# A change to a kernel

A Trainium2 kernel in raw Bass. Each change is traced through the code before it is run; then its result is given, and at the end why.

## The inputs

From the reference program:

~~~python
kernel_name = 'mk_decoder_preln_d1_seqx_r4_104d21'
~~~

The reference program's inputs, by name, type and shape:

~~~text
x: float32 [8, 512, 256]
ctx_1024: float32 [8, 512, 256]
mask_BxSxS2_ik1: int32 [8, 512, 512]
L0_attn_ln_g: float32 [256]
L0_attn_ln_b: float32 [256]
L0_attn_w_qkvb: float32 [256, 1024]
L0_attn_b_qkvb: float32 [1024]
L0_attn_w_out: float32 [256, 256]
L0_attn_b_out: float32 [256]
L0_xattn_gamma: float32 [256]
L0_xattn_beta: float32 [256]
L0_ffn_ln_g: float32 [256]
L0_ffn_ln_b: float32 [256]
L0_ffn_w1: float32 [1024, 256]
L0_ffn_w2: float32 [256, 1024]
~~~

## The kernel

This version passes the check below. Parts that the changes do not touch are left out, as marked.

~~~python
import math
from contextlib import ExitStack
import numpy as np
import concourse.bass as bass
from concourse import mybir
F32 = mybir.dt.float32
BF16 = mybir.dt.bfloat16
I32 = mybir.dt.int32
ALU = mybir.AluOpType
ACT = mybir.ActivationFunctionType
AX = mybir.AxisListType
P = 128
B, S, D = 8, 512, 256
NH, HD = 16, 16
NW = S // P
NT = B * NW
DC = D // P
FF = 1024
FC = FF // P
# ... lines 20 to 24 left out
SEG = 128
# ... lines 26 to 28 left out
ROUND = 12582912.0
BITS = 31
BLOCK = (18, 17)
SAMPLES, SAMPLE, SAMPLE_EVERY = (5, 8), 96, (96, 256)
# ... lines 33 to 35 left out
NB = NT // 4
# ... lines 37 to 40 left out
X_GROUPS = [(0, 2), (2, 8), (8, 14), (14, NCK)]
# ... lines 42 to 49 left out
def by_step(first):
    at = {}
    for q in range(len(GROUPS)):
        for k, n in enumerate(n for n in range(NT) if GROUP_OF[n] == q):
            at.setdefault(first[q] + k // 2, []).append(n)
# ... lines 55 to 70 left out
class Chain:
    def __init__(self, engine, sem):
        self.engine, self.sem, self.k = engine, sem, 0
    def issue(self, instruction):
        self.k += 1
        instruction.then_inc(self.sem, 1)
        return self.k
    def need(self, place):
        self.engine.wait_ge(self.sem, place)
    def __call__(self, instruction):
        self.need(self.issue(instruction))
    def restart(self):
        self.engine.sem_clear(self.sem)
        self.k = 0
def decoder(nc, x, ctx, mask, ln_g, ln_b, w_qkvb, b_qkvb, w_out, b_out, x_gamma, x_beta,
# ... lines 86 to 91 left out
    with ExitStack() as stack:
        def sb(name, shape, dt=F32):
            return stack.enter_context(nc.sbuf_tensor(name, shape, dt))
        def sem(name):
            return stack.enter_context(nc.semaphore(name))
# ... lines 97 to 110 left out
        w1q = sb("w1q", [P, FC, D], BF16)
# ... lines 112 to 136 left out
        wraw = [arena[:, k * 2 * FF:(k + 1) * 2 * FF].rearrange("p (c n) -> p c n", c=(FC, DC)[k]) for k in range(2)]
# ... lines 138 to 169 left out
        gT = take(NT * FF)
        g = gT.rearrange("p (n f) -> p n f", n=NT)
# ... lines 172 to 190 left out
        cand = take_work(NT * FF // SEG * 8)
# ... lines 192 to 194 left out
        gq = [t.bitcast(BF16) for t in (cand, cand2)]
        hq = [take_work(FF // 2).bitcast(BF16) for _ in range(2)]
        hqT = [take_work(FF // 2).bitcast(BF16) for _ in range(2)]
        spare = take_work(NT * FF // SEG * 2)
        kept, ranks, ones_b = spare[:, 0:256], spare[:, 256:320], spare[:, 320:384].bitcast(BF16)
        edge_marks = cand2.bitcast(mybir.dt.uint8)
        marks = [edge_marks[:, 4096 + 256 * e:4352 + 256 * e] for e in range(3)]
        w1t = take_work(DC * FF // 2).bitcast(BF16).rearrange("p (c n) -> p c n", c=DC)
        spare_at = [384]
        def a_few(n, dt=F32):
            spare_at[0] += n
            assert spare_at[0] <= NT * FF // SEG * 2
            return spare[:, spare_at[0] - n:spare_at[0]].bitcast(dt)
        counts, steps, bounds, tops = a_few(EDGES), a_few(EDGES + 1), a_few(3), a_few(8)
        chosen = a_few(3 * EDGES).rearrange("p (a n) -> p a n", a=3)
        edge_i = a_few(EDGES + 1, I32)
        edge = edge_i.bitcast(F32)
        shares = a_few(2, BF16)
        places, low_places, in_order = a_few(8), a_few(8), a_few(8)[0:1, :]
        at_place = a_few(16)[0:1, :].rearrange("p (a n) -> p a n", a=2)
        wanted, outside, guess, guess_f, passed, place, upper, quarter0 = (a_few(1) for _ in range(8))
        lower = [a_few(1) for _ in range(2)]
        quarter = [a_few(3) for _ in range(2)]
        trial = [a_few(3) for _ in range(2)]
        two, two_g = a_few(2), a_few(2)
        base3, fits, row3 = a_few(3), a_few(3), a_few(3)
        guess_i = a_few(1, I32)
        small = sb("small", [P, 28])
        at[0] = 0
        def few(n, dt=F32, rows=P):
            at[0] += n
            return small[0:rows, at[0] - n:at[0]].bitcast(dt)
        v_i = few(1, I32)
        c_i = few(1, I32)
        bits = [few(1, I32) for _ in range(2)]
        next_i = few(1, I32)
        drop_i = few(1, I32)
        keep_i = few(1, I32)
        cnt = few(1)
        acc = few(1)
        acc2 = few(2)
        row2b = few(2, rows=1)
        flag2 = few(2, I32)
        top2 = few(2)
        row2 = few(2, rows=1)
        lowv = few(1)
        amax = few(1)
        sq_s = few(2)
        deq = few(2)
        flag = few(2, I32)
        ps = [stack.enter_context(nc.psum_tensor(f"ps{k}", [P, 512], F32)) for k in range(4)]
        psG = stack.enter_context(nc.psum_tensor("psG", [P, 1024], F32))
        psX = stack.enter_context(nc.psum_tensor("psX", [P, 512], F32))
# ... lines 248 to 254 stand in the diff
             "consts dve pool_own tern_ready tern_T tern_out abs_ready abs_sum "
             "stat_ready biases_ready factors_ready rounded bounded x_sums").split()]
        w_in, vec_in, vec_T, vec_ready, wo_in, wraw_in, const_in = (
            sem(n) for n in "w_in vec_in vec_T vec_ready wo_in wraw_in const_in".split())
        x_in = [sem(f"x_in{k}") for k in range(len(X_GROUPS))]
        xs_in = [sem(f"xs_in{k}") for k in range(4)]
        (u_done, ut_ready, pre1, pre2, prod1, prod2, sexp_dve, kt_ready, rn_ready, k_ready, c_ready, x_done) = [
            sem(n) for n in ("u_done ut_ready pre1 pre2 prod1 prod2 sexp_dve kt_ready rn_ready k_ready c_ready "
                             "x_done").split()]
        (sexp_act, upd_out, ust_ready, kexp_ready, att_out, kraw_ready, oT_ready, dq_ready, beta_ready, nT_ready, qe_ready,
         xn_ready, xr_ready) = [sem(n) for n in (
             "sexp_act upd_out ust_ready kexp_ready att_out kraw_ready oT_ready dq_ready beta_ready nT_ready qe_ready "
             "xn_ready xr_ready").split()]
        (s_mm, uT_mm, g1_mm, g2_mm, ret_mm, rn_T, att_mm, k_mm, q_mm, beta_mm, n_mm, o_mm, w_mm, xn_T) = [
            sem(n) for n in ("s_mm uT_mm g1_mm g2_mm ret_mm rn_T att_mm k_mm q_mm beta_mm n_mm o_mm w_mm "
                             "xn_T").split()]
        att_masked, xb_ready, seeded, half_masked, pool_chain = (sem(n) for n in "att_masked xb_ready seeded half_masked pool_chain".split())
        ctx_in = [sem(f"ctx_in{k}") for k in range(4)]
        (ctx_T, ctxT_ready, q_ready, q_T, qT_ready, logit_mm, logit_ready, prob_ready,
         prob_T, probT_ready, pv_ready, y_ready) = [sem(n) for n in (
             "ctx_T ctxT_ready q_ready q_T qT_ready logit_mm logit_ready prob_ready "
             "prob_T probT_ready pv_ready y_ready").split()]
        (hq_ready, hq_T, hqT_ready, up_mm, act_own, gabs,
# ... lines 278 to 284 stand in the diff
             "h_ready h_last habs_ready cand_taken").split()]
        found = sem("found")
        part = [sem(f"part{k}") for k in range(2)]
        whole = [sem(f"whole{k}") for k in range(2)]
        slow_part = [sem(f"slow_part{k}") for k in range(2)]
        slow_whole = [sem(f"slow_whole{k}") for k in range(2)]
        slow_own = [sem(f"slow_own{k}") for k in range(2)]
        scale_ready = [sem(f"scale_ready{k}") for k in range(2)]
        C = 2
        block = stack.enter_context(nc.Block())
        def query_bank(n):
            return psG[:, 0:D]
        def logit_bank(n):
# ... lines 298 to 303 stand in the diff
        def flat(ap):
            return ap.rearrange("p a n -> p (a n)")
        def turned_norms_bank(m):
            return psS if m < 2 else ps[1]
        def wraw_piece(p):
            return flat(wraw[p // 4])[:, p % 4 * 512:p % 4 * 512 + 512]
        def load_x(engine, k, b):
            first, last = X_GROUPS[k]
            rows = x[b:b + 1, first * CT:last * CT, :].rearrange("a (n t) d -> t (a n) d", t=CT)
            engine.dma_start(xc[b * CT:(b + 1) * CT, first:last, :], rows).then_inc(x_in[k], 16)
        @block.sync
        def _(sp):
            for b in range(B // 2):
                load_x(sp, 0, b)
            for c in range(DC):
                sp.dma_start(wq_s[:, c, :], w_qkvb[c * P:(c + 1) * P, :]).then_inc(w_in, 16)
            for k in (1, 2):
                for b in range(B):
                    load_x(sp, k, b)
            sp.dma_start(wo_s, w_out.rearrange("(c p) n -> p c n", p=P)).then_inc(wo_in, 16)
            sp.dma_start(bb_s, everywhere(b_out)).then_inc(wo_in, 16)
            for b in range(B):
                load_x(sp, 3, b)
            sp.dma_start(wraw[0], w1.rearrange("(c p) n -> p c n", p=P)).then_inc(wraw_in, 16)
            sp.dma_start(wraw[1], w2.rearrange("(c p) n -> p c n", p=P)).then_inc(wraw_in, 16)
            def context(b):
                sp.dma_start(ctx_s[b % 4], ctx_v[:, b:b + 1].rearrange("p a k d -> p (a k) d")).then_inc(ctx_in[b % 4], 16)
                sp.dma_start(mask_s[b % 4], mask_v[:, b:b + 1].rearrange("p a w t -> p (a w) t")).then_inc(ctx_in[b % 4], 16)
            for j in range(NCK):
                w, c = j // 8, j % 8
                if j == 21:
                    sp.wait_ge(tern_ready, 8)
                    for b in range(2):
                        context(b)
                if j == NCK - 2:
                    sp.wait_ge(ret_mm, NCK)
                    for t, vec in ((xg_s, x_gamma), (xb_s, x_beta), (fg_s, f_g), (fb_s, f_b)):
                        sp.dma_start(t[:, :], everywhere(vec)).then_inc(const_in, 16)
                if j == NCK - 1:
                    sp.wait_ge(u_done, NCK)
                    context(2)
                sp.wait_ge(x_done, j + 1)
                for b in range(B):
                    sp.dma_start(xs[c * CT:(c + 1) * CT, w * B + b, :], xc[b * CT:(b + 1) * CT, j, :]).then_inc(xs_in[w], 16)
            sp.wait_ge(o_mm, NCK)
            context(3)
            for b in range(4, B):
# ... lines 351 to 359 left out
        def _(pool):
# ... lines 361 to 430 left out
            def attended_added(n):
                b, w = ORDER[n]
                i = w * B + b
                pool.wait_ge(yn_ready, n + 1)
# ... lines 435 to 457 left out
            def quantised(i):
                t = absb[i % 2][:, :]
                pool.wait_ge(hq_ready, i - 1)
                G.tensor_scalar(t, flat(y[:, 4 * i:4 * i + 4, :]), sq_s[:, 0:1], 127.0, ALU.mult, ALU.min).then_inc(hs_ready, 1)
                pool.wait_ge(hs_ready, i - 1)
                G.tensor_scalar(t, t, -128.0, ROUND, ALU.max, ALU.add).then_inc(hr_ready, 1)
            pool.wait_ge(hr_ready, 2)
            for i in range(2, NB):
                quantised(i)
        @block.scalar
        def _(act):
            A = nc.scalar
            def state(j):
                act.wait_ge(s_mm, j)
                for r in range(2, 4):
                    rows = slice(32 * r, 32 * r + 32)
                    for e in range(2):
                        cols = slice(32 * r + HD * e, 32 * r + HD * e + HD)
                        last = A.activation(sexp[rows, :, cols],
                                            psS[rows, :].rearrange("p (h n) -> p h n", n=32)[:, :, HD * e:HD * e + HD],
                                            ACT.Copy, scale=nparity[rows, e:e + 1])
# ... lines 479 to 484 left out
            def updates_turned(j):
                act.wait_ge(uT_mm, j + 1)
                act.wait_ge(o_mm, j)
                for e in range(2):
                    last = A.activation(ust[:, e, :].rearrange("p (h e d) -> p e h d", e=2, d=HD)[:, e],
                                        ps[0][:, 0:D].rearrange("p (h e d) -> p e h d", e=2, d=HD)[:, e], ACT.Copy)
# ... lines 491 to 499 left out
            def attention_out(j, r):
# ... lines 501 to 503 left out
                A.activation(attn[j % 2][:, r * 512:(r + 1) * 512], ps[(2, 0)[r % 2]][:, :], ACT.Copy).then_inc(att_out, 1)
            def keys(m):
                act.wait_ge(k_mm, m + 1)
                act.wait_ge(n_mm, m)
                for f in range(DC):
                    A.activation(kq[m % 4][:, f * P:(f + 1) * P], ps[1][:, f * P:(f + 1) * P], ACT.Identity,
                                 bias=bcol[:, DC + f:DC + f + 1])
                    last = A.activation(sq[:, f * P:(f + 1) * P], ps[1][:, f * P:(f + 1) * P], ACT.Square,
                                        bias=bcol[:, DC + f:DC + f + 1])
                last.then_inc(kraw_ready, 1)
            def outputs_turned(j):
                act.wait_ge(o_mm, j + 1)
                act.wait_ge(w_mm, j)
                A.activation(oT.rearrange("p (h t) -> p h t", t=CT),
                             psR[j % 2][:, :].rearrange("p (h k t) -> p h k t", k=2, t=CT)[:, :, 1], ACT.Copy, scale=-1.0).then_inc(oT_ready, 1)
            def queries(m):
                act.wait_ge(q_mm, m + 1)
                for f in range(DC):
                    last = A.activation(kq[m % 4][:, CW + f * P:CW + (f + 1) * P], ps[2][:, f * P:(f + 1) * P], ACT.Identity,
                                        bias=bcol[:, f:f + 1])
                last.then_inc(dq_ready, 1)
            def betas(m):
                act.wait_ge(beta_mm, m + 1)
                for f in range(DC):
                    last = A.activation(beta[m % 4][:, f * P:(f + 1) * P], ps[0][:, f * P:(f + 1) * P], ACT.Sigmoid,
                                        bias=bcol[:, 3 * DC + f:3 * DC + f + 1])
                last.then_inc(beta_ready, 1)
            def scaled_by_feature(m):
                act.wait_ge(xn_T, m + 1)
                for c in range(DC):
                    last = A.activation(nT[m % 4][:, c, :], ps[0][:, c * P:(c + 1) * P], ACT.Identity,
                                        bias=lnb_s[:, c:c + 1], scale=lng_s[:, c:c + 1])
                last.then_inc(nT_ready, 1)
            def queries_by_parity(j):
                act.wait_ge(att_mm, 4 * j)
                act.wait_ge(dq_ready, j + 1)
                for e in range(2):
                    last = A.activation(qe[:, :, e, :], kq[j % 4][:, CW:2 * CW].rearrange("p (f t) -> p f t", f=DC),
                                        ACT.Copy, scale=nparity[:, e:e + 1])
                last.then_inc(qe_ready, 1)
            def normed_x(i):
# ... lines 545 to 547 left out
                A.activation(xn[i % 2][:, :], xc[:, i, :], ACT.Identity,
                             bias=mean[:, i:i + 1], scale=scale1[:, i:i + 1]).then_inc(xn_ready, 1)
            def residual(j):
                act.wait_ge(xn_ready, j + 1)
                A.activation(xc[:, j, :], xc[:, j, :], ACT.Identity,
                             bias=shift1[:, j:j + 1], scale=rstd[:, j:j + 1]).then_inc(xr_ready, 1)
            x_moments = Chain(act, x_sums)
            def input_moments(k):
                first = X_GROUPS[3][0] + 2 * k
                if k == 0:
                    act.wait_ge(x_in[3], 16 * B)
                for i in range(first, first + 2):
# ... lines 560 to 563 left out
                x_moments(A.activation(mean[:, first:first + 2], mean[:, first:first + 2], ACT.Copy, scale=-1.0 / D))
                for i in range(first, first + 2):
# ... lines 566 to 575 left out
            def weights_rounded(p):
                act.wait_ge(factors_ready, 1)
                A.activation(wraw_piece(p), wraw_piece(p), ACT.Copy, scale=rgam[:, p // 4:p // 4 + 1],
# ... lines 579 to 595 left out
            def weights_turned(q):
                act.wait_ge(tern_T, q + 1)
                if q < 2:
                    A.activation(w1t[:, q, :], ps[q][:, :].bitcast(BF16), ACT.Copy).then_inc(tern_out, 1)
# ... lines 600 to 607 left out
            def row_means(w):
                act.wait_ge(act_own, (w + 1) * B)
                A.activation(qs[:, w * B:(w + 1) * B], s1[:, w * B:(w + 1) * B], ACT.Copy, scale=-1.0 / D).then_inc(means_known, 1)
# ... lines 611 to 646 left out
            def query(n):
# ... lines 648 to 652 left out
                A.activation(xn[n % 2][:, :], xs[:, i, :], ACT.Identity, bias=qs[:, i:i + 1],
                             scale=qr[:, i:i + 1]).then_inc(q_ready, 1)
            def query_turned(n):
# ... lines 656 to 658 left out
                A.activation(flat(nT[n % 2][:, :, :]), query_bank(n), ACT.Copy, scale=-1.0 / math.sqrt(D)).then_inc(qT_ready, 1)
            def softmax(n):
# ... lines 661 to 663 left out
                A.activation(prob[n % 2], logit[n % 2], ACT.Exp, bias=nmax[n % 4], scale=-1.0,
                             accum_out=psumr[n % 4]).then_inc(prob_ready, 1)
            def probabilities_turned(n):
# ... lines 667 to 669 left out
                A.activation(probT[n % 2], ps[prob_bank(n)][:, :], ACT.Copy).then_inc(probT_ready, 1)
            def attended_normed(n):
# ... lines 672 to 674 left out
                A.activation(y[:, i, :], y[:, i, :], ACT.Identity, bias=shift1[:, i:i + 1],
                             scale=rstd[:, i:i + 1]).then_inc(yn_ready, 1)
            def hidden_normed(n):
# ... lines 678 to 680 left out
                A.activation(y[:, i, :], xs[:, i, :], ACT.Identity, bias=shift1[:, i:i + 1],
                             scale=scale1[:, i:i + 1]).then_inc(hn_ready, 1)
# ... lines 683 to 699 left out
            A.activation(deq[:, 0:1], ones[:, 0:1], ACT.Sigmoid)
# ... lines 701 to 739 left out
                    early_work(j)
                    early_stats(j)
                if exists(j - 1):
                    outputs_turned(j - 1)
                if exists(m):
                    queries(m)
                    betas(m)
                    keys(m)
                if exists(m + 1):
                    scaled_by_feature(m + 1)
                if j == NCK - 1:
                    query(0)
                    query(1)
                    context_whole(0, 0)
                    context_whole(0, 1)
                    query_turned(0)
                    query_turned(1)
                    query(2)
            softmax(1)
            for n in range(STEPS):
                if n < NT:
                    probabilities_turned(n)
                if n + 3 < NT:
                    query(n + 3)
                if n in (4, 5):
                    context_piece(2, 2 * (n - 4))
                for k in NORMED_AT.get(n, ()):
                    attended_normed(k)
                for k in HIDDEN_AT.get(n, ()):
                    hidden_normed(k)
                for k in ABS_AT.get(n, ()):
                    hidden_abs(k)
                if n + 2 < NT:
                    softmax(n + 2)
                if n + 3 < NT:
                    query_turned(n + 3)
                if n in (4, 5):
                    context_piece(2, 2 * (n - 4) + 1)
                elif 6 <= n < NT - 6:
                    context_piece((n + 6) // 4, (n + 6) % 4)
            weights_turned(0)
            weights_turned(1)
            def quantised(i):
                act.wait_ge(hr_ready, i + 1)
                if i >= 2:
                    act.wait_ge(hq_T, i - 1)
                A.activation(hq[i % 2][:, :], absb[i % 2][:, :], ACT.Copy, bias=-ROUND).then_inc(hq_ready, 1)
# ... lines 787 to 798 stand in the diff
            turned(0)
            for i in range(NB):
                for f in range(FC):
                    gelu(i, f)
                    if f == 3 and i + 1 < NB:
                        turned(i + 1)
                if i + 2 < NB:
                    quantised(i + 2)
            weights_turned(2)
            weights_turned(3)
            act.wait_ge(picked, 2 * NT)
            act.wait_ge(found, 1)
            A.activation(two_g, two, ACT.Gelu, scale=deq[:, 0:1]).then_inc(cand_ready, 1)
            def scaled(u):
                A.activation(gT[:, u * FF:(u + 1) * FF], gT[:, u * FF:(u + 1) * FF], ACT.Copy,
                             scale=sq_s[:, 1:2], bias=ROUND).then_inc(gr_ready, 1)
            def quantised_gelu(u):
                act.wait_ge(gr_ready, on_act(u))
                if u >= 8:
                    act.wait_ge(down_mm, 4 * (u // 4 - 1))
                A.activation(gq[u // 4 % 2][:, u % 4 * FF:(u % 4 + 1) * FF], gT[:, u * FF:(u + 1) * FF], ACT.Copy,
                             bias=-ROUND).then_inc(ga_ready, 1)
            act.wait_ge(scale_ready[1], 1)
            for u in range(NT):
                if u not in SCALED_ON_DVE:
                    scaled(u)
                if u - 1 in ROUNDED_ON_ACT:
                    quantised_gelu(u - 1)
        @block.vector
        def _(v):
            V = nc.vector
            own = Chain(v, dve)
            v.sem_inc(out_ready, C)
            T = [t[:, 0:NT] for t in tmp]
            def seed(dst, t):
                own(V.tensor_scalar(dst.bitcast(I32), t.bitcast(I32), -0.5, SEED, ALU.mult, ALU.add))
            def cubic_step(dst, t, m):
                own(V.tensor_tensor(m, dst, dst, ALU.mult))
                own(V.tensor_tensor(m, m, t, ALU.mult))
                own(V.scalar_tensor_tensor(m, m, -10.0 / 3.0, m, ALU.add, ALU.mult))
                own(V.scalar_tensor_tensor(dst, m, 5.0, dst, ALU.add, ALU.mult))
            def newton_step(dst, t, m):
                own(V.tensor_tensor(m, dst, dst, ALU.mult))
                own(V.scalar_tensor_tensor(m, m, -0.5 * 0.375 ** 3, t, ALU.mult, ALU.mult))
                own(V.scalar_tensor_tensor(dst, m, 1.5 * 0.375, dst, ALU.add, ALU.mult))
            def rsqrt(dst, t, m):
                seed(dst, t)
# ... lines 846 to 865 left out
            def root_of(k):
                if k == 0:
                    return psY[:, 0:4].rearrange("p (e n) -> p e n", e=2)
# ... lines 869 to 902 left out
            def ternary_factors():
                v.wait_ge(abs_sum, 1)
                own(V.tensor_reduce(wsum[:, :], ps[1][:, 32:40].rearrange("p (k n) -> p k n", k=2), AX.X, ALU.add))
# ... lines 906 to 985 left out
            def near_products(m):
                v.wait_ge(g2_mm, m)
                for n, first in ((4, 1024), (2, 1536)):
                    key = kq[m % 4][:, 0:CW].rearrange("p (q t) -> p q t", t=2 * n)
                    V.tensor_tensor(PR[:, first:first + 16 * 8 * n].rearrange("p (q t s) -> p q t s", t=n, s=n),
# ... lines 991 to 1002 left out
            def key_norms(m):
# ... lines 1004 to 1006 left out
                squares, half = ps[1][:, 0:NH], ps[1][:, NH:2 * NH]
                own(V.tensor_scalar(squares, squares, -1.0, NORM_EPS * NORM_EPS, ALU.mult, ALU.max))
                own.issue(V.tensor_copy(ss, squares))
                own(V.tensor_scalar(half.bitcast(I32), squares.bitcast(I32), 1, None, ALU.logical_shift_right))
                own(V.tensor_scalar(root.bitcast(I32), half.bitcast(I32), -1.0, SEED, ALU.mult, ALU.add))
# ... lines 1012 to 1026 left out
            def x_added(j):
                v.wait_ge(w_mm, j + 1)
                v.wait_ge(xb_ready, j + 1)
                V.tensor_tensor(xc[:, j, :], xc[:, j, :], ps[2][:, 0:D], ALU.add).then_inc(x_done, 1)
# ... lines 1031 to 1091 left out
            def residual_stats(n):
# ... lines 1093 to 1096 left out
                else:
                    v.wait_ge(yn_ready, n + 1)
# ... lines 1099 to 1108 left out
            def hidden_largest(n):
                v.wait_ge(habs_ready, n + 1)
                for s in range(2):
                    last = V.max(cand[:, (2 * n + s) * 8:(2 * n + s) * 8 + 8], habs[n % 8][:, s * SEG:(s + 1) * SEG])
# ... lines 1113 to 1125 left out
            V.tensor_copy(columns[:, :], ps[2][:, 0:6 * DC]).then_inc(vec_ready, 1)
# ... lines 1127 to 1218 left out
            def largest(k, count, lo, chain, part_s, whole_s, pass_over):
# ... lines 1220 to 1222 left out
                def bit(r, k):
# ... lines 1224 to 1227 left out
                    chain(V.scalar_tensor_tensor(drop_i[:, :], psX[:, 0:1], float(count), bits[k][:, :],
# ... lines 1229 to 1239 left out
                chain(V.tensor_scalar(keep_i[:, :], psX[:, 0:1], float(lo), None, ALU.is_ge))
                pass_over("below")
                chain(V.tensor_copy(top2[:, 0:1], cnt[:, :]))
            def across(part_s, whole_s, n, chain):
                V.tensor_copy(acc2[:, :], top2[:, :]).then_inc(part_s, 1)
                v.wait_ge(whole_s, n)
                chain(V.tensor_reduce(row2[:, :], psX[0:1, 0:2 * P].rearrange("p (a n) -> p a n", a=2), AX.X, ALU.max))
                V.tensor_copy(row2b[:, :], row2[:, :]).then_inc(part_s, 1)
                v.wait_ge(whole_s, n + 1)
            def low_value(chain):
                chain(V.tensor_copy(lowv[:, :], psX[:, 0:1]))
                chain(V.copy_predicated(lowv[:, :], keep_i[:, :], v_i[:, :].bitcast(F32)))
            def narrowed(k, n_cand, hi, lo):
                values, n_kept = cand[:, 0:n_cand], n_cand // KEPT * 8
                c_f = c_i[:, :].bitcast(F32)
                for s in range(SAMPLES[k]):
                    first = s * SAMPLE_EVERY[k]
                    done = own.issue(V.max(ranks[:, 8 * s:8 * s + 8], cand[:, first:first + SAMPLE]))
# ... lines 1258 to 1268 left out
                own(V.tensor_scalar(guess, psX[:, 0:1], 1.0 / (P * SAMPLES[k]), None, ALU.mult))
# ... lines 1270 to 1277 left out
                total = psX[:, 0:EDGES]
# ... lines 1279 to 1295 left out
                for r in range(ROUNDS[k]):
# ... lines 1297 to 1322 left out
                    own(V.tensor_scalar(fits, psX[:, 0:3], wanted, None, ALU.is_ge, ALU.add, accum_out=passed))
# ... lines 1324 to 1331 left out
            def in_last_block(k, kept_k):
# ... lines 1333 to 1339 left out
                own.issue(V.tensor_scalar(place[0:1, :], psX[0:1, 3 * P:3 * P + 1], -1.0, wanted[0:1, :], ALU.mult, ALU.add))
                own.issue(V.max(in_order, psX[0:1, 0:2 * P]))
                own(V.tensor_reduce(row3[0:1, 2:3], psX[0:1, 2 * P:3 * P], AX.X, ALU.max))
# ... lines 1343 to 1346 left out
                own.issue(V.tensor_copy(v_i.bitcast(F32), psX[:, 0:1]))
                own(V.tensor_copy(lowv, psX[:, 1:2]))
            def at_found(k, kept_k, hi, lo):
# ... lines 1350 to 1355 left out
                own.issue(V.tensor_scalar(keep_i, psX[:, 3 * P:3 * P + 1], float(hi - lo), wanted, ALU.add, ALU.is_ge))
                V.tensor_reduce(row3[0:1, 0:2], psX[0:1, 0:2 * P].rearrange("p (a n) -> p a n", a=2), AX.X,
                                ALU.max).then_inc(part[k], 1)
                v.wait_ge(whole[k], 4 + ROUNDS[k])
                own(V.tensor_copy(two[:, 1:2], psX[:, 0:1]))
                V.copy_predicated(two[:, 1:2], keep_i, two[:, 0:1]).then_inc(found, 1)
                v.wait_ge(found, 1)
                own(V.tensor_tensor(flag[:, k:k + 1], psX[:, 1:2], two[:, 1:2], ALU.is_ge))
                v.wait_ge(cand_ready, 1)
                own.issue(V.tensor_copy(v_i.bitcast(F32), two_g[:, 0:1]))
                own(V.tensor_copy(lowv, two_g[:, 1:2]))
            def quantile(k, src, per_part, n_cand, negative_reach):
                lo, hi, wlo, whi = quantile_ranks(per_part * P)
                kept_k = narrowed(k, n_cand, hi, lo)
                if k == 0:
                    in_last_block(k, kept_k)
                    own(V.tensor_tensor(flag[:, k:k + 1], psX[:, 2:3], lowv[:, :], ALU.is_ge))
                else:
                    at_found(k, kept_k, hi, lo)
                V.scalar_tensor_tensor(flag2[:, k:k + 1], lowv[:, :], negative_reach, flag[:, k:k + 1],
                                       ALU.is_le, ALU.max).then_inc(part[k], 1)
                v.wait_ge(part[k], EDGES + 3 * ROUNDS[k] + 5)
                left_out = v.value_load(flag2[0:1, k:k + 1])
                with v.If(left_out > 0):
                    slow = Chain(v, slow_own[k])
                    n_chunk = per_part // FF
                    def in_all(what):
                        slow(V.memset(cnt[:, :], 0.0))
                        with v.Fori(0, n_chunk) as c:
                            slow.restart()
                            chunk = flat(src[:, bass.ds(c, 1), :])
                            slow(V.scalar_tensor_tensor(absb[0][:, :], chunk, -1.0, chunk, ALU.mult, ALU.max))
                            if what == "count":
                                slow(V.tensor_scalar(absb[1][:, :], absb[0][:, :], c_i[:, :].bitcast(F32), None,
                                                     ALU.is_ge, ALU.add, accum_out=acc[:, :]))
                                slow(V.tensor_tensor(cnt[:, :], cnt[:, :], acc[:, :], ALU.add))
                            else:
                                slow(V.scalar_tensor_tensor(absb[1][:, :], absb[0][:, :], c_i[:, :].bitcast(F32),
                                                            absb[0][:, :], ALU.is_lt, ALU.mult))
                                slow(V.tensor_reduce(acc[:, :], absb[1][:, :], AX.X, ALU.max))
                                slow(V.tensor_tensor(cnt[:, :], cnt[:, :], acc[:, :], ALU.max))
                        slow.restart()
                        if what == "count":
                            V.tensor_copy(acc2[:, 0:1], cnt[:, :]).then_inc(slow_part[k], 1)
                    largest(k, hi, lo, slow, slow_part[k], slow_whole[k], in_all)
                    across(slow_part[k], slow_whole[k], BITS + 2, slow)
                    low_value(slow)
                own(V.tensor_scalar(amax[:, :], v_i[:, :].bitcast(F32), whi, None, ALU.mult))
                own(V.scalar_tensor_tensor(amax[:, :], lowv[:, :], wlo, amax[:, :], ALU.mult, ALU.add))
                own(V.tensor_scalar(amax[:, :], amax[:, :], 1e-5, None, ALU.max))
                own(V.reciprocal(acc[:, :], amax[:, :]))
                own(V.tensor_scalar(sq_s[:, k:k + 1], acc[:, :], 127.0, None, ALU.mult))
                own(V.reciprocal(acc[:, :], sq_s[:, k:k + 1]))
                V.tensor_tensor(deq[:, k:k + 1], acc[:, :], gam[:, k:k + 1], ALU.mult).then_inc(scale_ready[k], 1)
                v.wait_ge(scale_ready[k], 1)
            h_chunks = y.rearrange("p (c a) d -> p c (a d)", a=FF // D)
            quantile(0, h_chunks, NT * D, NT * D // SEG * 8, -1.0)
            def quantised(i):
                t = absb[i % 2][:, :]
# ... lines 1415 to 1424 stand in the diff
            for i in range(NB):
                for f in range(FC):
                    largest_of(i * FC + f)
            v.wait_ge(picked, NT * 2)
            own.restart()
            quantile(1, g, NT * FF, NT * FF // SEG * 8, 0.1875)
            def clamped(u):
                t, q = gT[:, u * FF:(u + 1) * FF], gq[u // 4 % 2][:, u % 4 * FF:(u % 4 + 1) * FF]
                if u in ROUNDED_ON_ACT:
                    v.wait_ge(ga_ready, ROUNDED_ON_ACT.index(u) + 1)
                    V.tensor_scalar(q, q, 127.0, -128.0, ALU.min, ALU.max).then_inc(gd_ready, 1)
                    return
                if u in SCALED_ON_DVE:
                    own(V.tensor_scalar(t, t, sq_s[:, 1:2], ROUND, ALU.mult, ALU.add))
                else:
                    v.wait_ge(gr_ready, on_act(u))
                if u >= 8:
                    v.wait_ge(down_mm, 4 * (u // 4 - 1))
                own(V.tensor_scalar(q, t, ROUND + 127.0, -ROUND, ALU.min, ALU.add))
                V.tensor_scalar(q, q, -128.0, None, ALU.max).then_inc(gd_ready, 1)
            def added(n):
                v.wait_ge(down_mm, n + 1)
                xt = xs[:, n, :]
                V.scalar_tensor_tensor(xt, psO[n % 2], deq[:, 1:2], xt, ALU.mult, ALU.add).then_inc(out_ready, 1)
            own.restart()
            for u in (1, 0, 3, 2):
                clamped(u)
            for n in range(NT):
                if n + 4 < NT:
                    clamped(n + 4)
                added(n)
        @block.tensor
        def _(pe):
            M = nc.tensor
            def ternary_sums():
                pe.wait_ge(abs_ready, 8)
                pe.wait_ge(kraw_ready, 15)
                M.matmul(ps[1][:, 32:40], ones[:, :], wabs[:, :], start=True, stop=True).then_inc(abs_sum, 1)
            def weights_turned(q):
                if q == 0:
                    pe.wait_ge(tern_ready, 8)
                for r in range(8):
                    if q < 2:
                        bank, block = ps[q][:, :], w1q[:, r, q * P:(q + 1) * P]
                    else:
                        bank, block = psT[q - 2], w2q[:, r % 2, (4 * (q - 2) + r // 2) * P:(4 * (q - 2) + r // 2 + 1) * P]
                    last = M.transpose(bank.bitcast(BF16)[:, r * P:(r + 1) * P], block, ident_b[:, :])
                last.then_inc(tern_T, 1)
            def state(j):
                pe.wait_ge(ut_ready, j + 1)
                pe.wait_ge(kexp_ready, j + 1)
                for b in range(NH // 2):
                    last = M.matmul(psS[:, b * 64:b * 64 + 64], kexp[:, b, :], utm[:, b * 64:b * 64 + 64],
                                    start=j == 0 and b == 0, stop=True, skip_group_check=True)
                last.then_inc(s_mm, 1)
            def updates_turned(j):
# ... lines 1481 to 1484 left out
                for f in range(DC):
                    last = M.transpose(ps[0][:, f * P:(f + 1) * P], upd[:, f * P:(f + 1) * P], ident[:, :])
                last.then_inc(uT_mm, 1)
            def near_gram(m):
                pe.wait_ge(prod2, m + 1)
                pe.wait_ge(pre1, m + 1)
                M.matmul(psG[:, 0:512], block16[:, :], PR[:, 1024:1536], start=True, stop=True)
                M.matmul(psG[:, 512:896], block16[:, :], PR[:, 1536:1920], start=True, stop=True).then_inc(g2_mm, 1)
            def far_gram(m, f):
                pe.wait_ge(prod1, m + 1)
                pe.wait_ge(pre2, m)
                M.matmul(psG[:, f * 512:(f + 1) * 512], block16[:, :], PR[:, f * 512:(f + 1) * 512],
                         start=True, stop=True).then_inc(g1_mm, 1)
            def retrieval(m):
# ... lines 1499 to 1502 left out
                first = 2 * (m % 4)
                rows = padded[:, first:first + 3, :].rearrange("p z (k h t) -> p h z k t", k=2, t=CT)
                into = psR[m % 2][:, :].rearrange("p (h k t) -> p h k t", k=2, t=CT)
                for h in range(NH):
                    a, b = 1 if h == 0 else 0, 2 if h == NH - 1 else 3
                    last = M.matmul(into[:, h - 1 + a:h - 1 + b], sexp[:, h, :], rows[:, h, a:b],
                                    start=False, stop=True, skip_group_check=True)
                last.then_inc(ret_mm, 1)
            def norms_turned(m):
# ... lines 1512 to 1515 left out
                for f in range(DC):
                    last = M.transpose(turned_norms_bank(m)[:, f * P:(f + 1) * P], rn_wide[:, f * P:(f + 1) * P], ident[:, :])
                last.then_inc(rn_T, 1)
            def attention(j, r):
# ... lines 1520 to 1528 left out
                for f in range(DC):
                    last = M.matmul(ps[(2, 0)[r % 2]][:, f * 2 * P:(f + 1) * 2 * P], kq[j % 4][rows, f * P:(f + 1) * P],
                                    qe[rows, f].rearrange("p e t -> p (e t)"), start=True, stop=True)
                last.then_inc(att_mm, 1)
            def project(out, m, s, sem):
                for f in range(DC):
                    first = s * D + f * P
                    for c in range(DC):
                        last = M.matmul(out[:, f * P:(f + 1) * P], wq_s[:, c, first:first + P], nT[m % 4][:, c, :],
                                        start=c == 0, stop=c == DC - 1)
                last.then_inc(sem, 1)
            def queries(m):
                pe.wait_ge(dq_ready, m)
                pe.wait_ge(nT_ready, m + 1)
                project(ps[2], m, 0, q_mm)
            def betas(m):
                project(ps[0], m, 3, beta_mm)
            def keys(m):
# ... lines 1547 to 1549 left out
                project(ps[1], m, 1, k_mm)
            def values(m):
                into = psR[m % 2][:, :].rearrange("p (f b k t) -> p f k b t", f=DC, k=2, t=CT)
                for f in range(DC):
                    first = 2 * D + f * P
                    for c in range(DC):
                        last = M.matmul(into[:, f, 0], wq_s[:, c, first:first + P], nT[m % 4][:, c, :].rearrange("p (b t) -> p b t", t=CT),
# ... lines 1557 to 1559 left out
            def key_sums(m):
                pe.wait_ge(kraw_ready, m + 1)
                pick = block16[:, :].rearrange("p (h d) -> p h d", d=HD)[:, :, 0]
                for f in range(DC):
                    last = M.matmul(ps[1][:, f * B:(f + 1) * B], sq[:, f * P:(f + 1) * P], pick, start=True, stop=True)
                last.then_inc(n_mm, 1)
            def outputs(j):
# ... lines 1567 to 1569 left out
                for r in range(4):
                    for f in range(DC):
                        for e in range(2):
                            at_ = r * 512 + (2 * f + e) * P
                            cols = slice(f * P + 32 * r, f * P + 32 * r + 32)
                            last = M.matmul(into[32 * r:32 * r + 32, f, 1], ust[:, e, cols],
# ... lines 1576 to 1578 left out
            def mixed(j, m):
# ... lines 1580 to 1585 left out
                for c in range(DC):
                    last = M.matmul(ps[2][:, 0:D], oT[:, c * P:(c + 1) * P], wo_s[:, c, :], start=c == 0, stop=c == DC - 1)
                last.then_inc(w_mm, 1)
            def turn(m):
                pe.wait_ge(xn_ready, m + 1)
                pe.wait_ge(beta_ready, m)
                for c in range(DC):
                    last = M.transpose(ps[0][:, c * P:(c + 1) * P], xn[m % 2][:, c * P:(c + 1) * P], ident[:, :])
                last.then_inc(xn_T, 1)
            def context_whole(b, c):
# ... lines 1596 to 1600 left out
                for u in range(NW):
                    last = M.transpose(context_bank(b, c)[:, u * P:(u + 1) * P], ctx_s[b][:, u, c * P:(c + 1) * P], ident[:, :])
                last.then_inc(ctx_T, 1)
            def context_piece(b, p):
                pe.wait_ge(ctx_in[b % 4], 32 * (b // 4 + 1))
                pe.wait_ge(ctxT_ready, PIECES[b] + p)
                for u in range(2):
                    last = M.transpose(piece_bank[:, u * P:(u + 1) * P],
                                       ctx_s[b % 4][:, p % 2 * 2 + u, p // 2 * P:(p // 2 + 1) * P], ident[:, :])
                last.then_inc(ctx_T, 1)
            def query(n):
# ... lines 1612 to 1614 left out
                for c in range(DC):
                    last = M.transpose(query_bank(n)[:, c * P:(c + 1) * P], xn[n % 2][:, c * P:(c + 1) * P], ident[:, :])
                last.then_inc(q_T, 1)
            def logits(n):
# ... lines 1619 to 1627 left out
                for c in range(DC):
                    last = M.matmul(logit_bank(n), nT[n % 2][:, c, :], ctxT[b % 2][:, c, :], start=c == 0, stop=c == DC - 1)
                last.then_inc(logit_mm, 1)
            def probabilities(n):
# ... lines 1632 to 1636 left out
                for u in range(NW):
                    last = M.transpose(ps[prob_bank(n)][:, u * P:(u + 1) * P], prob[n % 2][:, u * P:(u + 1) * P], ident[:, :])
                last.then_inc(prob_T, 1)
            def attend(n):
# ... lines 1641 to 1644 left out
                for u in range(NW):
                    last = M.matmul(psO[n % 2], probT[n % 2][:, u * P:(u + 1) * P], ctx_s[b % 4][:, u, :],
# ... lines 1647 to 1651 left out
            for _ in range(30):
                M.matmul(psX[:, 0:P], ones[:, :], ones[:, :], start=True, stop=True)
            pe.wait_ge(consts, 4)
            pe.wait_ge(vec_in, 48)
            M.transpose(ps[2][:, 0:6 * DC], vector_rows, ident[0:6 * DC, 0:6 * DC]).then_inc(vec_T, 1)
# ... lines 1657 to 1745 left out
                    pe.wait_ge(qT_ready, n + 3)
                    if n in (4, 5):
                        context_piece(2, 2 * (n - 4) + 1)
                    elif 6 <= n < NT - 6:
                        context_piece((n + 6) // 4, (n + 6) % 4)
                    query(n + 3)
            def combine(part_s, whole_s):
                with pe.Fori(0, BITS + 1) as r:
                    pe.wait_ge(part_s, r + 1)
                    M.matmul(psX[:, 0:1], ones[:, :], acc2[:, 0:1], start=True, stop=True).then_inc(whole_s, 1)
                pe.wait_ge(part_s, BITS + 2)
                for c in range(2):
                    last = M.transpose(psX[0:1, c * P:(c + 1) * P], acc2[:, c:c + 1], ident[:, :])
                last.then_inc(whole_s, 1)
                pe.wait_ge(part_s, BITS + 3)
                M.matmul(psX[:, 0:2], ones[0:1, :], row2b[0:1, :], start=True, stop=True).then_inc(whole_s, 1)
            def quantile(k):
                pe.wait_ge(part[k], 1)
                M.matmul(psX[:, 0:1], ones[:, :], acc2[:, 0:1], start=True, stop=True).then_inc(whole[k], 1)
                pe.wait_ge(part[k], 1 + EDGES)
                M.matmul(psX[:, 0:EDGES], ones[:, :], counts, start=True, stop=True).then_inc(whole[k], 1)
                for r in range(ROUNDS[k]):
                    pe.wait_ge(part[k], 4 + EDGES + 3 * r)
                    M.matmul(psX[:, 0:3], ones_b, shares[:, 0:3], start=True, stop=True).then_inc(whole[k], 1)
                pe.wait_ge(part[k], 3 + EDGES + 3 * ROUNDS[k])
                M.matmul(psX[:, 3 * P:3 * P + 1], ones_b, shares[:, 0:1], start=True, stop=True)
                columns = (tops[:, 0:1], tops[:, 1:2], top2[:, 1:2]) if k == 0 else (tops[:, 0:1], top2[:, 1:2])
                for c, column in enumerate(columns):
                    last = M.transpose(psX[0:1, c * P:(c + 1) * P], column, ident[:, :])
                last.then_inc(whole[k], 1)
                pe.wait_ge(part[k], 4 + EDGES + 3 * ROUNDS[k])
                M.matmul(psX[:, 0:len(columns)], ones[0:1, :], row3[0:1, 0:len(columns)], start=True, stop=True).then_inc(whole[k], 1)
                pe.wait_ge(part[k], EDGES + 3 * ROUNDS[k] + 5)
                left_out = pe.value_load(flag2[0:1, k:k + 1])
                with pe.If(left_out > 0):
                    combine(slow_part[k], slow_whole[k])
            weights_turned(0)
            weights_turned(1)
            quantile(0)
            def turned(i):
                pe.wait_ge(hq_ready, i + 1)
                if i >= 2:
                    pe.wait_ge(hqT_ready, i - 1)
                bank = psT[i % 2].bitcast(BF16)
                for c in range(DC):
                    for r in range(4):
                        last = M.transpose(bank[:, (c * 4 + r) * P:(c * 4 + r + 1) * P],
                                           hq[i % 2][:, r * D + c * P:r * D + (c + 1) * P], ident_b[:, :])
# ... lines 1794 to 1821 stand in the diff
            weights_turned(3)
            quantile(1)
            pe.wait_ge(tern_out, 4)
            for n in range(NT):
                i, r = n // 4, n % 4
                if r == 0:
                    pe.wait_ge(gd_ready, 4 * (i + 1))
                if n >= 2:
                    pe.wait_ge(out_ready, n - 1 + C)
                for f in range(FC):
                    first = f * 512 + r * P
                    last = M.matmul(psO[n % 2], gq[i % 2][:, first:first + P], w2t[:, f, :], start=f == 0, stop=f == FC - 1)
                last.then_inc(down_mm, 1)
NAMES = ["x", "ctx_1024", "mask_BxSxS2_ik1", "L0_attn_ln_g", "L0_attn_ln_b", "L0_attn_w_qkvb",
         "L0_attn_b_qkvb", "L0_attn_w_out", "L0_attn_b_out", "L0_xattn_gamma", "L0_xattn_beta",
         "L0_ffn_ln_g", "L0_ffn_ln_b", "L0_ffn_w1", "L0_ffn_w2"]
def kernel(**inputs):
    import concourse.bacc as bacc
    from concourse.bass_utils import run_bass_kernel_spmd
    nc = bacc.Bacc("TRN2", target_bir_lowering=False, num_devices=1)
    arrays, args = {}, []
    for name in NAMES:
        a = np.ascontiguousarray(inputs[name])
        arrays[f"in_{name}"] = a
        args.append(nc.dram_tensor(f"in_{name}", a.shape, mybir.dt.from_np(a.dtype), kind="ExternalInput").ap())
    out = nc.dram_tensor("out", (B, S, D), F32, kind="ExternalOutput").ap()
    decoder(nc, *args, out)
    r = run_bass_kernel_spmd(nc, [arrays], core_ids=[0])
    return r.results[0]["out"]
~~~

## The check

Each version is built for the chip and then run in the instruction-level simulator with its race detector on. The run must end, and the outputs must be finite and agree with the reference within bounds. A version can fail by a data race, a semaphore race, a deadlock, NaN or inf, wrong values, a read of memory that it has not written, or a refusal by the build. The simulator fills memory that was never written with NaN and refuses most reads of bytes that still belong to an earlier tile.

## Change 1, to the kernel above

~~~diff
--- before.py
+++ after.py
@@ -248,7 +248,6 @@
         psY = stack.enter_context(nc.psum_tensor("psY", [P, 512], F32))
         psT = [psG[:, 0:512], psG[:, 512:1024]]
         psO = [psX[:, 0:D], psY[:, 0:D]]
-        tok_ps = [ps[3], psX, psY]
         psS, psR = ps[3], [psX, psY]
         (consts, dve, pool_own, tern_ready, tern_T, tern_out, abs_ready, abs_sum,
          stat_ready, biases_ready, factors_ready, rounded, bounded, x_sums) = [sem(n) for n in (
@@ -278,7 +277,7 @@
          gr_ready, gc_ready, ga_ready, gd_ready, down_mm, out_ready, stored) = [sem(n) for n in (
              "hq_ready hq_T hqT_ready up_mm act_own gabs "
              "gr_ready gc_ready ga_ready gd_ready down_mm out_ready stored").split()]
-        yn_ready, hr_ready, hs_ready, tok_mm, picked, cand_ready = [sem(n) for n in "yn_ready hr_ready hs_ready tok_mm picked cand_ready".split()]
+        yn_ready, hr_ready, hs_ready, picked, cand_ready = [sem(n) for n in "yn_ready hr_ready hs_ready picked cand_ready".split()]
         (means_known, squares_known, q_known, yn_known, hn_known, hn_ready, xbeta_ready, y_scaled, x2_ready, h_scaled,
          h_ready, h_last, habs_ready, cand_taken) = [sem(n) for n in (
              "means_known squares_known q_known yn_known hn_known hn_ready xbeta_ready y_scaled x2_ready h_scaled "
@@ -298,6 +297,8 @@
             return (ps[1][:, :], psG[:, 512:1024], ps[0][:, :])[n % 3]
         def prob_bank(n):
             return 3 - n % 2
+        def up_bank(n):
+            return (ps + [psX, psY])[n % 6][:, :]
         def context_bank(b, c):
             return ((ps[3][:, :], psG[:, 512:1024]), (ps[2][:, :], psX[:, :]))[b][c]
         piece_bank = psG[:, D:2 * D]
@@ -787,12 +788,12 @@
             def turned(i):
                 act.wait_ge(hq_T, i + 1)
                 if i >= 2:
-                    act.wait_ge(tok_mm, FC * (i - 1))
+                    act.wait_ge(up_mm, FC * (i - 1))
                 A.activation(hqT[i % 2][:, :], psT[i % 2].bitcast(BF16), ACT.Copy).then_inc(hqT_ready, 1)
             def gelu(i, f):
                 n = i * FC + f
-                act.wait_ge(up_mm, n + 1)
-                A.activation(gT[:, n * 512:(n + 1) * 512], ps[n % 3][:, :], ACT.Gelu, scale=deq[:, 0:1]).then_inc(gabs, 1)
+                act.wait_ge(picked, n + 1)
+                A.activation(gT[:, n * 512:(n + 1) * 512], up_bank(n), ACT.Gelu, scale=deq[:, 0:1]).then_inc(gabs, 1)
             act.wait_ge(scale_ready[0], 1)
             quantised(0)
             quantised(1)
@@ -1415,10 +1416,10 @@
                 own(V.tensor_scalar(t, flat(y[:, 4 * i:4 * i + 4, :]), sq_s[:, 0:1], 127.0, ALU.mult, ALU.min))
                 V.tensor_scalar(t, t, -128.0, ROUND, ALU.max, ALU.add).then_inc(hr_ready, 1)
             def largest_of(n):
-                v.wait_ge(tok_mm, n + 1)
+                v.wait_ge(up_mm, n + 1)
                 for s in range(4):
                     seg = 4 * n + s
-                    last = V.max(cand[:, seg * 8:seg * 8 + 8], tok_ps[n % 3][:, s * SEG:(s + 1) * SEG])
+                    last = V.max(cand[:, seg * 8:seg * 8 + 8], up_bank(n)[:, s * SEG:(s + 1) * SEG])
                 last.then_inc(picked, 1)
             quantised(0)
             quantised(1)
@@ -1794,28 +1795,18 @@
                 last.then_inc(hq_T, 1)
             def up(i, f):
                 n = i * FC + f
-                if n >= 3:
-                    pe.wait_ge(gabs, n - 2)
+                if n >= 6:
+                    pe.wait_ge(gabs, n - 5)
                 for c in range(DC):
-                    last = M.matmul(ps[n % 3][:, :], w1t[:, c, f * P:(f + 1) * P], hqT[i % 2][:, c * 512:(c + 1) * 512],
+                    last = M.matmul(up_bank(n), w1t[:, c, f * P:(f + 1) * P], hqT[i % 2][:, c * 512:(c + 1) * 512],
                                     start=c == 0, stop=c == DC - 1)
                 last.then_inc(up_mm, 1)
-            def up_by_token(i, f):
-                n, r, half = i * FC + f, f // 2, f % 2
-                if n >= 3:
-                    pe.wait_ge(picked, n - 2)
-                for c in range(DC):
-                    first = c * 512 + r * P
-                    last = M.matmul(tok_ps[n % 3][:, :], hqT[i % 2][:, first:first + P], w1t[:, c, half * 512:half * 512 + 512],
-                                    start=c == 0, stop=c == DC - 1)
-                last.then_inc(tok_mm, 1)
             turned(0)
             pe.wait_ge(tern_out, 2)
             for i in range(NB):
                 pe.wait_ge(hqT_ready, i + 1)
                 for f in range(FC):
                     up(i, f)
-                    up_by_token(i, f)
                     if f == 1 and i + 1 < NB:
                         turned(i + 1)
             weights_turned(2)
~~~

### Trace

1. The hunks in order.
- `tok_ps` (ps[3], psX, psY) is deleted.
- Semaphore `tok_mm` is deleted; `picked` and `cand_ready` stay.
- `up_bank(n)` is new: one of ps[0], ps[1], ps[2], ps[3], psX, psY by n % 6.
- ScalarE `turned(i)` waits `up_mm >= FC*(i-1)` instead of `tok_mm`.
- ScalarE `gelu` waits `picked >= n+1` instead of `up_mm >= n+1` and reads `up_bank(n)` instead of ps[n % 3].
- VectorE `largest_of(n)` waits `up_mm >= n+1` and reads `up_bank(n)`.
- TensorE `up` waits `gabs >= n-5` from n = 6 and writes `up_bank(n)`; `up_by_token` and its `picked` wait go.

2. Shapes and names. psX and psY are `[P, 512]` F32, one 2 KiB bank each, as are ps[0] to ps[3]. `(ps + [psX, psY])` joins two Python lists of tensors, and `[:, :]` gives an AP. The matmul output has 512 columns, one bank. VectorE and ScalarE may read PSUM. FC = 8, NB = 8, so n runs 0 to 63. No printed use of `tok_ps` or `tok_mm` remains.

3. Values: can the candidates come from the feature layout? Before, group n held 128 tokens by 512 features; eight groups per i covered 4 x 2 x 512 columns. Now group n holds 128 features by 512 tokens. Both cover the same products for block i, each once. `cand` still receives 64 x 4 x 8 entries. The quantile runs over all partitions, so only the multiset matters. A segment with more than eight large values is a different matter, since segments now hold one feature each; `flag2` then goes positive and `v.If(left_out > 0)` searches `g` in full. That branch reads `g` after `cand_ready`, which ScalarE posts behind all gelus. No wrong value follows from the layout.

4. Steady-state bank reuse. For n = 0 to 5 TensorE writes ps[0], ps[1], ps[2], ps[3], psX, psY without a gabs wait. At n = 6 it waits gabs >= 1, so gelu(0) has finished with ps[0]. At n = 30 it waits gabs >= 25, so gelu(24) is done, the previous user of ps[0]. At n = 63 it waits gabs >= 58, so gelu(57), the previous user of ps[3], is done. Each gelu(n) waits `picked >= n+1`, so the VectorE reads of the bank precede it. Within the loop TensorE, VectorE and ScalarE take each bank in turn, and the two readers never share it at one time.

5. First use of the banks. ps[0] and ps[1] hold the turned w1 pieces; `pe.wait_ge(tern_out, 2)` covers ScalarE's copies. psX holds results of quantile(0); VectorE's last reads precede its `scale_ready[0]` and `hr_ready` increments, which ScalarE waits for before `hq_ready`, which TensorE waits for in `turned(0)`. psX is now first written at n = 4 and ps[3] at n = 3. This entry is closed.

6. hqT reuse. `turned(2)` overwrites hqT[0], read by up(0, 0..7). It waits up_mm >= 8, the completion of those eight. `turned(7)` waits 48, covering block 5. TensorE finishes matmuls in program order, so the count stands for all of them. Closed.

7. Deadlock? gelu(0) needs picked 1, which needs up_mm 1, which needs hqT_ready 1. ScalarE issues `turned(i+1)` after gelu f = 3; TensorE issues its own `turned(i+1)` after f == 1, which at i = 0 needs only hq_ready 2, already issued. At i = 1, f = 1 (n = 9) it needs gabs >= 4 first, and the transpose needs hq_ready 3, from `quantised(2)` after gelu(0, 7). ScalarE reaches that once groups 0 to 7 are picked, which needs gabs 2 at most. No cycle.

8. Exit from the loop. After n = 63 TensorE runs `weights_turned(2)`, `weights_turned(3)`, then `quantile(1)`. The `weights_turned` body waits only if q == 0 and writes psT, that is psG. quantile(1) opens with `pe.wait_ge(part[k], 1)` and `M.matmul(psX[:, 0:1], ones[:, :], acc2[:, 0:1], start=True, ...)`. Who last read psX? Residue 4 of 6: 4, 10, ..., 52, 58. The last is n = 58, read by V.max and then by ScalarE's gelu(58). Is gelu(58) ordered before this write?

9. Its completion is gabs = 59. TensorE's highest gabs wait is 58, at n = 63, so it vouches for gelu 0 to 57. VectorE reaches the sender of part[1] after `v.wait_ge(picked, NT * 2)`, that is 64. `picked` is posted by VectorE itself, and gelu(58) runs after picked 59, in no way before picked 64. VectorE's up_mm >= 64 inherits only gabs 58 from TensorE. ScalarE's next posts toward the others are `weights_turned(2)`/(3) via `tern_out` (TensorE waits for 4 only after quantile(1)) and `cand_ready` (VectorE waits for it in `at_found`, after several psX rounds). No printed edge carries gabs 59 to the write.

10. Before the change ScalarE's gelus read only ps[0] to ps[2] here, and psX was read by VectorE alone, so `part[1]`, sent behind `picked` 64, was enough. Now a ScalarE read of psX and a TensorE write of psX have no order. The Trainium skill's PSUM page states that a TensorE write and a ScalarE read on the same bank and quadrant at once raise a collision; the columns here overlap as well. The sender of the first part[1] increment is among the left-out lines of `narrowed`; a wait there on gabs would close it, but none is printed. In time gelu(58) is probably over, since VectorE still has groups 59 to 63 and the samples to do; that is timing and not an ordering.

11. psY: last gelu is n = 59. Its next writer is `psO[1]` in the down projection, after gd_ready and tern_out 4, which ScalarE posts behind all gelus. Ordered. ps[0] to ps[3] have no printed later writer.

12. Weighing: values, deadlock and the loop's own rotation hold. The first open access is TensorE's first psX write of quantile(1) against gelu(58)'s read of psX. It is missing on every schedule as an ordering, so the race detector should be the first to object.

Verdict before the run: it fails with a data race (chance of passing: 18 in 100).

### Result

The version failed with a data race.

~~~text
PsumBankConflict: PSUM bank conflict (core 0): PE WRITE(psX) and the earlier Activation READ(psX) both use PSUM bank 6, partitions 0-31, and nothing orders them: the earlier instruction is Activation instruction #1409 and engine PE is only synchronized with Activation instructions through #1408.
Prior Instruction I-4664 : ACT Activation wait:S[picked]>=59 out=[dt.float32@arena_set+29696:[[32768, 128], [1, 512]]] in=[dt.float32@psX_set:[[512, 128], [1, 512]], 0, dt.float32@small_set+23:[[28, 128], [1, 1]], 0] func=ActivationFunctionType.Gelu  update:S[gabs]++1
Current Instruction I-15245 :  PE Matmult wait:S[part1]>=1 out=[dt.float32@psX_set:[[512, 128], [1, 1]]] in=[dt.float32@small_set+9:[[28, 128], [1, 1]], dt.float32@ones_set:[[128, 128], [1, 128]]] start_tensor_calc=True stop_tensor_calc=True tile_size=(128, 128) tile_position=(0, 0)  update:S[whole1]++1
~~~

## Trying a fix

Steps 8 to 10 of the trace found it: the Activation read waits `picked>=59`, so it is gelu(58) on psX, and the PE write waits `part1>=1`, opening `quantile(1)`. TensorE's last wait, gabs 58, stops at gelu(57). The write must wait for gabs 59.

~~~diff
--- before.py
+++ after.py
@@ -1812,4 +1812,5 @@
             weights_turned(2)
             weights_turned(3)
+            pe.wait_ge(gabs, NB * FC - 5)
             quantile(1)
             pe.wait_ge(tern_out, 4)
~~~

gabs 59 is the completion of gelu(58), the last ScalarE read of psX, so every psX write in `quantile(1)` and the VectorE reads behind `whole[1]` are ordered after it. The gelus need nothing from `part[1]`, so no cycle arises, and 59 of 64 is reachable. psY is covered by `tern_out` 4. What remains is the changed grouping of the candidates, which the unprinted lines of `narrowed` and the full search must handle. Chance of passing: 85 in 100.

The patched version passed the check.

The run confirms that gabs 59 orders the pair and that the regrouped candidates pass in the simulator; the patched version was not run on a chip. The wait cures the fault with no more order than needed: gelu(59) to gelu(63) may still overlap the first write of `quantile(1)`. It gives up only that write's overlap with gelu(58), since gabs 58 at n = 63 already ordered the earlier ones. A VectorE wait for gabs 59 after `v.wait_ge(picked, NT * 2)` would also serve, provided that VectorE sends the first `part[1]` increment, which stands in left-out lines.

## Why change 1 failed

The deciding rule is in the Trainium skill's PSUM page: TensorE writing while ScalarE reads one bank and quadrant raises `PSUM_COLLISION`, and the colliding reader mostly gets wrong data. Before the change ScalarE's gelus read ps[0] to ps[2], so TensorE's wait for `part[1]`, sent behind VectorE's wait for `picked` 64, was enough to protect psX. Whether the two meet on a chip was not tried.

The trace in hindsight. Steps 8 and 9 decided it, and they hold. Step 10 left open a possible `gabs` wait in the left-out lines of `narrowed`; the result settles that none orders the pair. Step 5 closed first use for ps[0], ps[1] and psX, yet gave no line for psY at n = 5, ps[2] or the earlier users of ps[3]; the patched version passed with those uses unchanged. It also supports the values and deadlock findings of steps 3 and 7 in the simulator. Step 10's remark that `gelu(58)` is probably over remains a guess about timing. The trace named no second fault, and none showed.

To carry over. When a second engine starts reading a PSUM bank in a rotating pool, find the last group on each bank and check that the next writer after the loop is ordered after that reader's completion, by the reader's own semaphore or by a chain of waits that starts from it or from a later compute instruction or drain of the same engine. A lagged wait such as `n - 5` by itself leaves the last groups uncovered.
